# A change to a kernel

A Trainium2 kernel in raw Bass. Each change is traced through the code before it is run; then its result is given, and at the end why.

## The inputs

From the reference program:

~~~python
kernel_name = 'mk_decoder_preln_d2_seqx_r8_8986c2'
~~~

The reference program's inputs, by name, type and shape:

~~~text
x: float32 [4, 256, 256]
ctx_2048: float32 [4, 1601, 256]
L0_attn_Wq: float32 [2048, 256]
L0_attn_Wk: float32 [2048, 256]
L0_attn_Wv: float32 [2048, 256]
L0_attn_Wg: float32 [2048, 256]
L0_attn_Wo: float32 [256, 2048]
L0_attn_Ws1: float32 [16, 256]
L0_attn_Ws2: float32 [1024, 16]
L0_attn_bs2: float32 [1024]
L0_attn_g_norm_weight: float32 [128]
L0_xattn_q_w: float32 [256, 256]
L0_xattn_q_b: float32 [256]
L0_xattn_k_w: float32 [256, 256]
L0_xattn_k_b: float32 [256]
L0_xattn_v_w: float32 [256, 256]
L0_xattn_v_b: float32 [256]
L0_xattn_k_img_w: float32 [256, 256]
L0_xattn_k_img_b: float32 [256]
L0_xattn_v_img_w: float32 [256, 256]
L0_xattn_v_img_b: float32 [256]
L0_xattn_o_w: float32 [256, 256]
L0_xattn_o_b: float32 [256]
L0_xattn_norm_q_w: float32 [256]
L0_xattn_norm_k_w: float32 [256]
L0_xattn_norm_k_img_w: float32 [256]
L0_ffn_gate_w: float32 [256, 8]
L0_ffn_base_gate_up: float32 [256, 1024]
L0_ffn_base_down: float32 [512, 256]
L0_ffn_expert_gate_up: float32 [8, 256, 1024]
L0_ffn_expert_down: float32 [8, 512, 256]
L1_attn_W_attn: float32 [256, 768]
L1_attn_W_proj: float32 [256, 256]
L1_attn_lambda_q1: float32 [256]
L1_attn_lambda_k1: float32 [256]
L1_attn_lambda_q2: float32 [256]
L1_attn_lambda_k2: float32 [256]
L1_ffn_gate_w: float32 [704, 256]
L1_ffn_up_w: float32 [704, 256]
L1_ffn_down_w: float32 [256, 704]
L1_ffn_gate_s: float32 [704]
L1_ffn_up_s: float32 [704]
L1_ffn_down_s: float32 [256]
~~~

## The kernel

This version passes the check below. Parts that the changes do not touch are left out, as marked.

~~~python
from contextlib import ExitStack
import numpy as np
import concourse.bass as bass
from concourse import mybir
F32 = mybir.dt.float32
BF16 = mybir.dt.bfloat16
I32 = mybir.dt.int32
U32 = mybir.dt.uint32
ALU = mybir.AluOpType
ACT = mybir.ActivationFunctionType
AX = mybir.AxisListType
P = 128
B, T, D = 4, 256, 256
NT = B * T // P
DC = D // P
TB = T // P
HEADS = 16
CTX = 1601
IMG = 257
TXT = CTX - IMG
BANK = 512
DK = 128
# ... lines 23 to 27 left out
HD = D // HEADS
K_PARTS = (0, 1, 0, 2, 1, 0)
Q_PARTS = (0, 0, 1, 0, 1, 2)
STACK = HD * len(K_PARTS)
UNIT = HEADS // DC
GROUP = 4
VW = HD + 1
# ... lines 35 to 38 left out
LAMBDA_INIT = 0.2
MASKED = -10000.0
LN_EPS = 1e-5
# ... lines 42 to 55 left out
        lo, hi = at[name]
# ... lines 57 to 67 left out
    aug = np.zeros((P, CTX), np.float32)
# ... lines 69 to 79 left out
    af = np.zeros((P, 3, T), np.float32)
    for j in range(3):
        k0 = (10 + j) * P
        k1 = min(k0 + P, CTX)
# ... lines 84 to 90 left out
    put("experts", np.tile(np.arange(EXPERTS, dtype=np.float32), (P, 1)))
# ... lines 92 to 94 left out
class Lane:
    def __init__(self, sem):
        self.sem, self.count, self.todo, self.seen = sem, 0, [], {}
    def wait(self, *after):
        for token in after:
            if token is None or token == ():
                continue
            if isinstance(token, list) or isinstance(token[0], (tuple, list)):
                self.wait(*token)
                continue
            sem, n = token
            if self.seen.get(id(sem), 0) < n:
                self.seen[id(sem)] = n
                self.todo.append(lambda e, sem=sem, n=n: e.wait_ge(sem, n))
    def __call__(self, emit, *after):
        self.wait(*after)
        self.count += 1
        self.todo.append(lambda e: emit(e).then_inc(self.sem, 1))
        return (self.sem, self.count)
    def dma(self, out, in_, done, *after):
        self.wait(*after)
        done[1] += 16
        self.todo.append(lambda e: e.dma_start(out, in_).then_inc(done[0], 16))
        return (done[0], done[1])
# ... lines 119 to 121 left out
class Ring:
    def __init__(self, buffers):
        self.buffers, self.free, self.n = buffers, [()] * len(buffers), 0
        self.held = [False] * len(buffers)
    def ready(self):
        return not self.held[self.n % len(self.buffers)]
    def take(self):
        i = self.n % len(self.buffers)
        assert not self.held[i]
        self.held[i] = True
        self.n += 1
        return i, self.buffers[i], self.free[i]
    def give(self, i, *tokens):
        self.held[i] = False
        self.free[i] = list(tokens)
def build(nc, a, out, layers=6, start=0):
    whole = ExitStack()
    with whole:
        sem_n = [0]
        def sem(name):
            return whole.enter_context(nc.semaphore(name))
        pe, act, dve, pool, sp = (Lane(sem(f"{n}_done")) for n in ("pe", "act", "dve", "pool", "sp"))
        lanes = (pe, act, dve, pool, sp)
        banks = [whole.enter_context(nc.psum_tensor(f"bank{i}", [P, 2, BANK], F32)) for i in range(4)]
        bank = [banks[i // 2][:, i % 2, :] for i in range(8)]
        all_dma = []
        def dma_sem(name):
            s = [sem(name), 0]
            all_dma.append(s)
            return s
        def barrier():
            marks = [(l.sem, l.count) for l in lanes if l.count] + [tuple(s) for s in all_dma if s[1]]
            for l in lanes:
                l.wait(*marks)
            for s in all_dma:
                free_sems.append(s)
            all_dma.clear()
        free_sems = []
        def load_sem(name):
            if free_sems:
                s = free_sems.pop()
                all_dma.append(s)
                return s
            return dma_sem(name)
        def alloc(ctx, name, shape, dt=F32):
            return ctx.enter_context(nc.sbuf_tensor(name, shape, dt))
        x = alloc(whole, "x", [P, NT, D])
        hT = alloc(whole, "hT", [P, DC, B * T])
        ident = alloc(whole, "ident", [P, P])
        ident_bf = alloc(whole, "ident_bf", [P, P], BF16)
        magic = 0x5F3759DF
        at, _ = const_layout()
        def const(name):
            lo, hi = at[name]
# ... lines 176 to 179 left out
        id_in = act.dma(ident[:], const("ident"), s_id)
        x_ready = [x_in] * NT
        id_bf = pool(lambda e: e.tensor_copy(ident_bf[:], ident[:]), id_in)
        def rsqrt(lane, y, v, t, *after):
            k = lane(lambda e: e.tensor_scalar(t.bitcast(I32), v.bitcast(I32), 1, None,
                                               ALU.logical_shift_right), *after)
            k = lane(lambda e: e.tensor_scalar(y.bitcast(I32), t.bitcast(I32), -1.0, float(magic),
                                               ALU.mult, ALU.add), k)
            for _ in range(3):
                k = lane(lambda e: e.scalar_tensor_tensor(t, y, -0.5, y, ALU.mult, ALU.mult), k)
# ... lines 190 to 225 stand in the diff
                    return alloc(ctx, "gsa_" + name, shape, dt)
                HT = HEADS * DK
                G8 = 8
                wq, wk, wv, wg = (sb(n, [P, DC, HT]) for n in ("wq", "wk", "wv", "wg"))
                wo = sb("wo", [P, HEADS, D])
                ws1 = sb("ws1", [P, DC, RANK])
                ws2 = sb("ws2", [P, HEADS * SLOTS])
                u = sb("u", [P, T])
# ... lines 234 to 240 stand in the diff
                enz = sb("enz", [P, TB, HEADS * SLOTS])
                v = sb("v", [P, TB, HT])
# ... lines 243 to 245 left out
                aT = Ring([sb(f"aT{i}", [P, 3 * P]) for i in range(2)])
                w2T = Ring([sb(f"w2T{i}", [P, 3 * P]) for i in range(2)])
                sm = Ring([sb(f"sm{i}", [P, TB, BANK]) for i in range(2)])
# ... lines 249 to 255 stand in the diff
                ogT = Ring([sb(f"ogT{i}", [P, HEADS, P]) for i in range(1)])
                loads = {}
                def load(lane, key, dst, src):
                    loads[key] = lane.dma(dst, src, load_sem(f"gsa_{key}"))
# ... lines 260 to 263 left out
                loads["ws2"] = sp.dma(ws2[0:RANK + 1, :], a["Ws2T"], load_sem("gsa_ws2"), zero_ws2)
# ... lines 265 to 269 left out
                load(act, "causal", causal[:], const("causal"))
                load(sp, "wg", wg[:], a["WgT"].rearrange("(c p) n -> p c n", p=P))
                load(sp, "wo", wo[:], a["WoT"].rearrange("(h p) n -> p h n", p=P))
# ... lines 273 to 280 stand in the diff
                back = Ring(bank[5:8])
                state = {"ok_free": (), "es_free": (), "v_free": (), "u_free": one_u}
# ... lines 283 to 358 left out
                def scores(b, g, info):
                    cols = slice(b * T, (b + 1) * T)
                    hr = h_ready[b * TB:(b + 1) * TB]
                    def project(h):
# ... lines 363 to 373 left out
                        H = DK // 2
                        def wide(tab, lo, hi):
                            return tab[lo:hi, :].unsqueeze(1).broadcast_to([hi - lo, 2, T])
                        k1 = dve(lambda e, b1=b1, p3=p3: e.tensor_tensor(b1[:], p3, wide(cos, 0, P), ALU.mult), t, f1, loads["cos"])
                        k2 = dve(lambda e, b2=b2, p3=p3: e.tensor_tensor(b2[0:H], p3[H:P], wide(sin, H, P), ALU.mult), t, f2, loads["sin"])
                        k3 = dve(lambda e, b2=b2, p3=p3: e.tensor_tensor(b2[H:P], p3[0:H], wide(sin, 0, H), ALU.mult), t)
                        front.give(j, k3)
                        qi, qb, qf = qk.take()
# ... lines 382 to 385 left out
                    def score(h, qi, qb, ready):
                        j, ps, free = front.take()
                        def mm(e, ps=ps):
                            e.matmul(ps[:, 0:T], qb[:, 1, 0:P], qb[:, 0, :], start=True, stop=True)
                            return e.matmul(ps[:, T:T + P], qb[:, 1, P:T], qb[:, 0, P:T], start=True, stop=True)
# ... lines 391 to 397 stand in the diff
                        o = (h % G8) * SLOTS
                        hs = slice(h * SLOTS, (h + 1) * SLOTS)
# ... lines 400 to 431 left out
                    k1 = dve(lambda e: e.tensor_reduce(ssb[:, :, g * G8:(g + 1) * G8], v4, AX.X, ALU.add), x_, ssf)
                    k2 = pool(lambda e: e.tensor_tensor(sbuf[:], sbuf[:], enz[:, :, hs], ALU.mult), k1)
                    info.update(sm=(si, sbuf, k2), ssum=(ssi, ssb), ssum_ready=k1, esT=state["esT"], v=state["v"])
                    yield
                def outputs(b, g, info):
# ... lines 437 to 442 left out
                    for hp in range(g * G8 // 2, (g + 1) * G8 // 2):
                        o = (hp - g * G8 // 2) * P
                        j, ps, free = back.take()
                        def turn(e, ps=ps, o=o):
                            for i in range(TB):
                                m = e.transpose(ps[:, i * P:(i + 1) * P], sbuf[:, i, o:o + P], ident[:])
                            return m
# ... lines 450 to 489 left out
                                m = e.matmul(o1, wb[:, T:T + P], v[:, 1, vs], start=False, stop=True)
                            return m
# ... lines 492 to 502 stand in the diff
                        back.give(j, k)
                        tg.give(ti, k)
# ... lines 505 to 507 left out
                    if g == HEADS // G8 - 1:
                        state["es_free"] = (pe.sem, pe.count)
                        state["v_free"] = (pe.sem, pe.count)
# ... lines 511 to 518 left out
                        for i in range(TB):
# ... lines 520 to 525 left out
                            for h4 in range(0, HEADS, 4):
                                j, ps, free = back.take()
                                def turn(e, ps=ps, i=i, h4=h4):
                                    for h in range(4):
                                        m = e.transpose(ps[:, h * P:(h + 1) * P], ogb[:, i, (h4 + h) * DK:(h4 + h + 1) * DK], ident[:])
                                    return m
# ... lines 532 to 543 left out
                            ogT.give(oi, t)
                            n_ = b * TB + i
# ... lines 546 to 551 stand in the diff
                for b in range(B):
                    for g in range(HEADS // G8):
# ... lines 554 to 569 left out
                for _ in pending:
                    pass
                barrier()
# ... lines 573 to 579 stand in the diff
            dram = nc.dram_tensor(f"{tag}_q_parts", (3, D, B * T), BF16, kind="Internal").ap()
            done = load_sem(f"{tag}_qparts")
# ... lines 582 to 584 left out
        class Attention:
            def __init__(self, ctx, tag, queries, keys, scale, tiles, chunks, sets, masked=False):
# ... lines 587 to 589 left out
                def sb(name, shape, dt=F32):
                    return alloc(ctx, f"{tag}_{name}", shape, dt)
# ... lines 592 to 597 left out
                self.k_sem = [load_sem(f"{tag}_kst{i}") for i in range(2)]
                self.q_sem = [load_sem(f"{tag}_qst{i}") for i in range(2)]
                self.n_sem = [load_sem(f"{tag}_neg{i}") for i in range(2)]
                self.vaug = Ring([sb(f"vaug{i}", [P, self.nk, HEADS, VW]) for i in range(2)])
                self.parts = Ring([sb("parts0", [P, 3, DC, keys], BF16)])
                self.pw_sem = load_sem(f"{tag}_kparts")
# ... lines 604 to 607 left out
                self.neg = sb("neg", [P, TB, 2, 3, UNIT], BF16)
                self.negT = Ring([sb(f"negT{i}", [2 * 3 * UNIT, TB, P], BF16) for i in range(2)])
                self.e = Ring([sb(f"e{i}", [P, GROUP, T]) for i in range(3)])
# ... lines 611 to 618 stand in the diff
                aug = sb("aug", [P, keys])
# ... lines 620 to 630 stand in the diff
            def store_k(self, b, pi, parts, *after):
                for c in range(DC):
# ... lines 633 to 635 left out
            def load_unit(self, b, c):
                ki, kb, kf = self.kst.take()
                qi, qb, qf = self.qst.take()
# ... lines 639 to 641 left out
                for s, p in enumerate(Q_PARTS):
                    q_in = sp.dma(qb[s * HD:(s + 1) * HD],
                                  self.q_dram[p, c * P:(c + 1) * P, b * T:(b + 1) * T].rearrange("(h r) t -> r h t", r=HD),
                                  self.q_sem[qi], self.q_stored, qf)
                self.units[b, c] = dict(ki=ki, kb=kb, k_in=k_in, qi=qi, qb=qb, q_in=q_in)
            def maxima(self, b, c):
                u = self.units[b, c]
                kb, qb = u["kb"], u["qb"]
# ... lines 650 to 684 left out
                if self.masked:
                    u["em"] = self.em.take()
                    emi, emb, emf = u["em"]
# ... lines 688 to 694 stand in the diff
                def turn(e, psb=psb):
                    for i in range(TB):
                        m = e.transpose(psb[0:rows, i * P:(i + 1) * P], neg[:, i, 0:S].rearrange("p s q h -> p (s q h)"), ident_bf[:])
                    return m
# ... lines 699 to 703 left out
                for s in range(3 * S):
                    n_in = sp.dma(qb[STACK + s:STACK + s + 1], nb[s * UNIT:(s + 1) * UNIT].rearrange("h i t -> h (i t)"),
                                  self.n_sem[u["qi"]], r)
# ... lines 707 to 713 stand in the diff
                work = [(hg, n) for hg in range(UNIT // GROUP) for n in range(self.nk)]
                pend = None
                acc = {}
                def sums(hg, n, ei, eb, ready):
                    if n == 0:
                        acc[hg] = self.acc_bank.take()
                    aj, ps, afree = acc[hg]
                    rows, use = self.tiles[n][1], self.tiles[n][2]
                    def mm(e, ps=ps, n=n, eb=eb, hg=hg):
                        for (r0, r1, s, first, last) in use:
                            for h in range(GROUP):
                                m = e.matmul(ps[32 * h:32 * h + VW, s * T:(s + 1) * T], vb[r0:r1, n, c * UNIT + hg * GROUP + h, :],
                                             eb[r0:r1, h, :], start=first, stop=last, skip_group_check=True)
                        return m
# ... lines 728 to 734 stand in the diff
                    pen = self.masked and n >= 10
                    def mm(e, bb=bb, hg=hg, k0=k0, rows=rows, pen=pen, n=n):
# ... lines 737 to 745 left out
                    t = pe(mm, u["n_in"], u["k_in"], self.kst_aug[u["ki"]], free, self.pen_ready if pen else None)
                    ei, eb, ef = self.e.take()
# ... lines 748 to 753 stand in the diff
                    last = t
                    yield
                self.kst.give(u["ki"], last)
                self.qst.give(u["qi"], last)
                sums(*pend)
                yield
            def finish(self, b, c, hg, aj, ps, t):
                S = self.sets
# ... lines 762 to 767 stand in the diff
                        m = e.transpose(fp[:, n * P:(n + 1) * P], sbuf[:, n * P:(n + 1) * P], ident[:])
                    return m
                t = pe(turn, k, free)
                self.accs.give(si, t)
# ... lines 772 to 779 stand in the diff
                pa = self.part_att[:, 0:S * TB]
                if self.masked:
# ... lines 782 to 786 left out
                    k = dve(lambda e: e.tensor_tensor(pa, pa, f4[:, :, :, 0:VW], ALU.add), k, t)
                    self.work.give(j, k)
# ... lines 789 to 796 stand in the diff
                    k = dve(lambda e: e.tensor_tensor(dst, f4[:, :, :, 0:HD], rb, ALU.mult), k, af)
                    self.work.give(j, k)
                    self.pa_free = k
                else:
                    k = dve(lambda e: e.tensor_tensor(pa[:, :, :, 0:HD], f4[:, :, :, 0:HD], rb, ALU.mult), k)
# ... lines 802 to 810 stand in the diff
                        if c == 0:
                            yield from prep(b)
                        while not (self.kst.ready() and self.qst.ready()):
                            yield "held"
                        self.load_unit(b, c)
                        for _ in range(self.delay):
                            yield
# ... lines 818 to 823 stand in the diff
                for _ in self.maxima(0, 0):
# ... lines 825 to 843 stand in the diff
                j, ps, free = A.work.take()
                def turn(e, ps=ps, i=i):
                    for c in range(DC):
                        m = e.transpose(ps[:, c * P:(c + 1) * P], ab[:, i, c * P:(c + 1) * P], ident[:])
                    return m
                t = pe(turn, ready, free)
# ... lines 850 to 856 stand in the diff
                    for c in range(DC):
                        m = e.matmul(ps[:, 0:D], tb[:, c, i * P:(i + 1) * P], wo[:, c, :], start=(c == 0), stop=(c == DC - 1))
                    return m
                t = pe(mm, cps, wo_ready, free)
                n = b * TB + i
                k = x_ready[n]
                if bias is not None:
# ... lines 864 to 869 stand in the diff
            mixed = TXT - TXT // P * P
            tiles.append((TXT // P * P, mixed + 1, [(0, mixed, 0, False, True), (mixed, mixed + 1, 1, True, False)]))
# ... lines 872 to 875 left out
            with ExitStack() as qctx:
                work = Ring(bank[5:8])
# ... lines 878 to 881 left out
                sq = alloc(qctx, "xa_sq", [P, D])
# ... lines 883 to 885 left out
                sq_ = load_sem("xa_wq")
# ... lines 887 to 903 left out
                done = []
                for n in range(NT):
                    k1 = dve(lambda e, n=n: e.scalar_tensor_tensor(q[:, n, :], q[:, n, :], sr[:, n:n + 1], nq[:], ALU.mult, ALU.mult), k, q_in)
                    j, ps, free = work.take()
                    def turn(e, ps=ps, n=n):
                        for c in range(DC):
                            m = e.transpose(ps[:, c * P:(c + 1) * P], q[:, n, c * P:(c + 1) * P], ident[:])
                        return m
# ... lines 912 to 920 left out
                barrier()
            with ExitStack() as ctx:
# ... lines 923 to 925 left out
                A.attT = Ring([sb("attT", [P, DC, T])])
                A.pace, A.delay = 3.6, 16
                wkv = [sb(f"wkv{s}", [P, DC, 2 * D]) for s in range(2)]
                wo = sb("wo", [P, DC, D])
                bo = sb("bo", [P, D])
                bkv = [sb(f"bkv{s}", [P, 2 * D]) for s in range(2)]
                nk = [sb(f"nk{s}", [P, D]) for s in range(2)]
                sw = load_sem("xa_w")
# ... lines 934 to 939 left out
                w_in = sp.dma(wo[:], a["xa_o_w"].rearrange("(c p) n -> p c n", p=P), sw)
                NKT = len(tiles)
                ctxT = Ring([sb("ctxT", [P, DC, CTX])])
                c_sem = [load_sem(f"xa_ctxT{i}") for i in range(1)]
# ... lines 944 to 949 left out
                def prep(b):
                    ci, cb, cf = ctxT.take()
                    c_in = act.dma(cb[:], a["ctxT_split"][b].rearrange("(c p) k -> p c k", p=P), c_sem[ci], cf)
                    vi, vb, vf = A.vaug.take()
                    ks, vs = [], []
                    for n, (k0, rows, use) in enumerate(tiles):
# ... lines 956 to 972 left out
                        yield
                    ctxT.give(ci, t)
                    A.v_of[b] = (vi, vb, vs)
# ... lines 976 to 987 stand in the diff
                                m = e.transpose(ps[:, c * P:c * P + rows], kk[0:rows, n, c * P:(c + 1) * P], ident[0:rows, 0:rows])
                            return m
# ... lines 990 to 996 left out
                        done.append(kd)
                        yield
# ... lines 999 to 1007 stand in the diff
            tiles = [(n * P, P, [(0, P, 0, n == 0, n == TB - 1)]) for n in range(TB)]
            with ExitStack() as ctx:
# ... lines 1010 to 1012 left out
                A.attT = Ring([sb("attT", [P, DC, T])])
                A.pace, A.delay = 6.0, 6
                w = sb("w", [P, DC, 3 * D])
                wp = sb("wp", [P, DC, D])
# ... lines 1017 to 1023 left out
                s_l, s_w = load_sem("da_l"), load_sem("da_w")
# ... lines 1025 to 1028 left out
                w_in = sp.dma(w[:], a["W_attn_heads"].rearrange("(c p) n -> p c n", p=P), s_w)
                wp_ready = pool(lambda e: e.tensor_scalar(wp[:], wp[:], 1.0 - LAMBDA_INIT, None, ALU.mult), w_in)
# ... lines 1031 to 1040 left out
                qf = Ring([sb(f"qf{i}", [P, BANK]) for i in range(2)])
                r1 = Ring([sb(f"r1{i}", [P, BANK]) for i in range(2)])
                done = []
                for c in range(DC):
                    for f in range(0, B * T, BANK):
# ... lines 1046 to 1051 left out
                        qi, qb, qfr = qf.take()
# ... lines 1053 to 1061 left out
                def prep(b):
                    pi, pb, pf = A.parts.take()
                    done = []
                    for c in range(DC):
                        j, ps, free = A.work.take()
                        def mm(e, ps=ps, c=c):
                            for d in range(DC):
                                m = e.matmul(ps[:, 0:T], w[:, d, D + c * P:D + (c + 1) * P], hT[:, d, b * T:(b + 1) * T],
                                             start=(d == 0), stop=(d == DC - 1))
                            return m
                        t = pe(mm, w_in, h_ready, free)
                        ri, rb, rf = r1.take()
                        pp = [pb[:, i, c, :] for i in range(3)]
                        kr, kd = split(ps[:, 0:T], *pp, rb[:, 0:T], [rf, pf], t)
                        A.work.give(j, kr)
                        r1.give(ri, kd)
                        done.append(kd)
                        yield
                    A.store_k(b, pi, pb, done)
                    vi, vb, vf = A.vaug.take()
                    vs = []
                    for i in range(TB):
                        j, ps, free = A.work.take()
                        def mm(e, ps=ps, i=i):
                            for d in range(DC):
                                m = e.matmul(ps[:, 0:D], hT[:, d, (b * TB + i) * P:(b * TB + i + 1) * P], w[:, d, 2 * D:3 * D],
                                             start=(d == 0), stop=(d == DC - 1))
                            return m
                        t = pe(mm, free)
                        k = dve(lambda e, ps=ps, i=i: e.tensor_copy(vb[:, i, :, 0:HD], ps[:, 0:D].rearrange("p (h w) -> p h w", h=HEADS)),
                                t, vf, A.v_ones[vi])
                        A.work.give(j, k)
                        vs.append(k)
# ... lines 1095 to 1103 stand in the diff
            full = CTX // P
            tiles = [(n * P, P, [(0, P, 0, n == 0, False)]) for n in range(full)]
            tiles.append((full * P, CTX - full * P, [(0, CTX - full * P, 0, False, True)]))
            chunks = [(0, 401), (401, 801), (801, 1201), (1201, CTX)]
            with ExitStack() as q_ctx:
                qp = alloc(q_ctx, "ca_qp", [P, 3, DC, B * T], BF16)
                r1 = [alloc(q_ctx, f"ca_qr{i}", [P, B * T]) for i in range(DC)]
                done = []
# ... lines 1112 to 1115 left out
                barrier()
            with ExitStack() as ctx:
# ... lines 1118 to 1125 left out
                after = sb("after", [P, 3, T])
                hid = Ring([sb(f"hid{i}", [P, TB, HEADS, VW]) for i in range(2)])
                A.hid_of = {}
                A.bias_ready = dve(lambda e: e.memset(A.masked_bias[:], MASKED))
                s_c = load_sem("ca_c")
                with ExitStack() as q_ctx:
# ... lines 1132 to 1137 left out
                    k1 = pool(lambda e: e.tensor_copy(A.pen_q[:].rearrange("p i k -> p (i k)"), pq[:]), c_in)
                    k2 = pool(lambda e: e.tensor_copy(A.pen_k[:].rearrange("p i k -> p (i k)"), pk[:]), c_in)
                    A.pen_ready = [k1, k2]
                    barrier()
                ctxT = Ring([sb("ctxT", [P, DC, CTX])])
                r1 = Ring([sb("r1", [P, CTX])])
# ... lines 1144 to 1150 stand in the diff
                    act.dma(wb[:, 0:full, :], a["ctx"][b, 0:full * P, :].rearrange("(n p) d -> p n d", p=P), v_sem, wf)
                    v_in = act.dma(wb[0:CTX - full * P, full, :], a["ctx"][b, full * P:CTX, :], v_sem)
                    pi, pb, pf = A.parts.take()
                    done = []
                    for c in range(DC):
                        ri, rb, rf = r1.take()
                        pp = [pb[:, i, c, :] for i in range(3)]
# ... lines 1158 to 1164 stand in the diff
                    k = pool(lambda e: e.tensor_copy(vb[:, 0:full, :, 0:HD], wb[:, 0:full, :].rearrange("p n (h w) -> p n h w", h=HEADS)),
                             v_in, vf, A.v_ones[vi])
                    k2 = pool(lambda e: e.tensor_copy(vb[0:CTX - full * P, full, :, 0:HD],
# ... lines 1168 to 1174 stand in the diff
                        j, ps, free = A.work.take()
                        def mm(e, ps=ps, i=i):
                            for n in range(3):
                                rows = tiles[10 + n][1]
                                m = e.matmul(ps[:, 0:W], after[0:rows, n, i * P:(i + 1) * P],
                                             vb[0:rows, 10 + n].rearrange("p h w -> p (h w)"), start=(n == 0), stop=(n == 2))
                            return m
                        t = pe(mm, k, k2, c_in, free)
                        k3 = dve(lambda e, ps=ps, i=i: e.tensor_copy(hb[:, i].rearrange("p h w -> p (h w)"), ps[:, 0:W]), t, hf)
                        A.work.give(j, k3)
                        ks.append(k3)
# ... lines 1186 to 1200 stand in the diff
                def sb(name, shape, dt=F32):
                    return alloc(ctx, "moe_" + name, shape, dt)
# ... lines 1203 to 1205 left out
                s_g = load_sem("moe_gate")
# ... lines 1207 to 1210 left out
                w_sem = [load_sem(f"moe_w{i}") for i in range(3)]
# ... lines 1212 to 1217 left out
                tg = Ring([sb(f"tg{i}", [P, BANK]) for i in range(3)])
                hm = Ring([sb(f"hm{i}", [P, IC, BANK]) for i in range(2)])
                ring = Ring(bank[0:6])
# ... lines 1221 to 1240 left out
                for n in range(NT):
                    k1 = dve(lambda e, n=n: e.max(top[:, n, :], pr[:, n, :]), k)
# ... lines 1243 to 1323 left out
                barrier()
        def feed_forward(h_ready):
            with ExitStack() as ctx:
                def sb(name, shape, dt=F32):
                    return alloc(ctx, "ffn_" + name, shape, dt)
# ... lines 1329 to 1332 left out
                s_w, s_s = load_sem("ffn_w"), load_sem("ffn_s")
# ... lines 1334 to 1347 left out
                for i in range(I1C):
                    k1 = pool(lambda e, i=i, r=size[i]: e.tensor_scalar(wd[0:r, i, :], wd[0:r, i, :], sc[0:r, i:i + 1], None, ALU.mult), gh_ready, w_in)
                    wr.append(pool(lambda e, i=i, r=size[i]: e.tensor_tensor(wd[0:r, i, :], wd[0:r, i, :], ds[0:r, :], ALU.mult), k1))
                tg = Ring([sb(f"tg{i}", [P, BANK]) for i in range(3)])
                hm = [sb(f"hm{i}", [P, I1C, BANK]) for i in range(2)]
                ring = Ring(bank[0:6])
                yring = Ring(bank[6:8])
                for half in range(2):
# ... lines 1356 to 1376 left out
                    for n in range(BANK // P):
# ... lines 1378 to 1385 left out
                        x_ready[m_] = dve(lambda e, ps=ps, m_=m_: e.tensor_tensor(x[:, m_, :], x[:, m_, :], ps[:, 0:D], ALU.add), t, x_ready[m_])
                        yring.give(j, x_ready[m_])
# ... lines 1388 to 1394 stand in the diff
            stored = sp.dma(o_v[:, n:n + 2, :], x[:, n:n + 2, :], s_out, x_ready[n], x_ready[n + 1])
        sp.wait(stored)
# ... lines 1397 to 1406 left out
def arrays_of(i):
    f = {k: np.asarray(v) for k, v in i.items()}
    ctx = f["ctx_2048"]
    half = D // HEADS // 2
    W = f["L1_attn_W_attn"]
    C = D // 2
    q1, k1, q2, k2 = (W[:, n * C:(n + 1) * C].reshape(D, HEADS, half) for n in range(4))
# ... lines 1414 to 1449 left out
~~~

## The check

Each version is built for the chip and then run in the instruction-level simulator with its race detector on. The run must end, and the outputs must be finite and agree with the reference within bounds. A version can fail by a data race, a semaphore race, a deadlock, NaN or inf, wrong values, a read of memory that it has not written, or a refusal by the build. The simulator fills memory that was never written with NaN and refuses most reads of bytes that still belong to an earlier tile. The race detector takes semaphore waits and drains, with what follows from them, as order. Queue order serves between TensorE's matmuls and transposes, except in the row-tile case below; on another engine it does not order a compute instruction's write after an earlier compute instruction's read, whatever the distance. It also counts as data races, when nothing orders them, two engines on one PSUM bank and 32-partition quadrant, reads included; two matmuls from different row tiles of one tiling mode into one bank and quadrant; and two Pool instructions in which different Q7 cores both read or both write the same 16 partitions, the cores being counted from each operand's start partition. A wait on an engine's compute instruction covers its earlier compute instructions. Most reads of SBUF or PSUM bytes last written under another tensor's name are refused, padding included.

## Change 1, to the kernel above

~~~diff
--- before.py
+++ after.py
@@ -190,36 +190,44 @@
                 k = lane(lambda e: e.tensor_tensor(t, t, v, ALU.mult), k)
                 k = lane(lambda e: e.scalar_tensor_tensor(y, t, 1.5, y, ALU.add, ALU.mult), k)
             return k
-        def layernorm(tag):
-            with ExitStack() as ctx:
-                stats = alloc(ctx, f"{tag}_stats", [P, NT, 6])
-                mv = alloc(ctx, f"{tag}_mv", [P, NT, 2])
-                var = alloc(ctx, f"{tag}_var", [P, NT])
-                tmp = alloc(ctx, f"{tag}_tmp", [P, NT])
-                rstd = alloc(ctx, f"{tag}_rstd", [P, NT])
-                h = alloc(ctx, f"{tag}_h", [P, NT, D])
-                k = [dve(lambda e, i=i: e.bn_stats(stats[:, i, :], x[:, i, :]), x_ready[i])
-                     for i in range(NT)]
-                k = [dve(lambda e, i=i: e.bn_aggr(mv[:, i, :], stats[:, i, :]), k[i])
-                     for i in range(NT)]
-                k = dve(lambda e: e.tensor_scalar(var[:], mv[:, :, 1], LN_EPS, None, ALU.add), k)
-                k = rsqrt(dve, rstd[:], var[:], tmp[:], k)
-                ring = Ring(bank[:4])
-                done = [None] * NT
-                for i in range(NT):
-                    n = dve(lambda e, i=i: e.tensor_scalar(h[:, i, :], x[:, i, :], mv[:, i, 0:1],
-                                                           rstd[:, i:i + 1], ALU.subtract, ALU.mult), k)
-                    j, ps, free = ring.take()
-                    def turn(e, i=i, ps=ps):
-                        for c in range(DC):
-                            m = e.transpose(ps[:, c * P:(c + 1) * P], h[:, i, c * P:(c + 1) * P], ident[:])
-                        return m
-                    t = pe(turn, n, id_in, free)
-                    done[i] = act(lambda e, i=i, ps=ps: e.copy(
-                        hT[:, :, i * P:(i + 1) * P], ps[:, 0:D].rearrange("p (c t) -> p c t", c=DC)), t)
-                    ring.give(j, done[i])
-                barrier()
-            return done
+        stats = alloc(whole, "stats", [P, NT, 6])
+        mv = alloc(whole, "mv", [P, NT, 2])
+        var, rtmp, rstd = (alloc(whole, n, [P, NT]) for n in ("var", "rtmp", "rstd"))
+        h_ring = Ring([alloc(whole, f"h{i}", [P, D]) for i in range(2)])
+        normed = [None] * NT
+        rstd_free = [None]
+        def norm_stats(lo, hi):
+            k = [dve(lambda e, i=i: e.bn_stats(stats[:, i, :], x[:, i, :]), x_ready[i]) for i in range(lo, hi)]
+            k = [dve(lambda e, i=i: e.bn_aggr(mv[:, i, :], stats[:, i, :]), k) for i in range(lo, hi)]
+            k = dve(lambda e: e.tensor_scalar(var[:, lo:hi], mv[:, lo:hi, 1], LN_EPS, None, ALU.add), k)
+            return rsqrt(dve, rstd[:, lo:hi], var[:, lo:hi], rtmp[:, lo:hi], k)
+        def norm_tile(i, stat, ring):
+            hi_, h, hf = h_ring.take()
+            n = dve(lambda e: e.tensor_scalar(h[:], x[:, i, :], mv[:, i, 0:1], rstd[:, i:i + 1], ALU.subtract, ALU.mult), stat, hf)
+            yield
+            yield
+            j, ps, free = ring.take()
+            def turn(e):
+                for c in range(DC):
+                    m = e.transpose(ps[:, c * P:(c + 1) * P], h[:, c * P:(c + 1) * P], ident[:])
+                return m
+            t = pe(turn, n, id_in, free)
+            h_ring.give(hi_, t)
+            normed[i] = act(lambda e: e.copy(hT[:, :, i * P:(i + 1) * P], ps[:, 0:D].rearrange("p (c t) -> p c t", c=DC)), t)
+            ring.give(j, normed[i])
+            yield
+        def normed_ahead(b, ring):
+            stat = norm_stats(b * TB, (b + 1) * TB)
+            yield
+            yield
+            for i in range(b * TB, (b + 1) * TB):
+                yield from norm_tile(i, stat, ring)
+        def norm_all():
+            ring = Ring(bank[:4])
+            stat = norm_stats(0, NT)
+            for i in range(0, NT, 2):
+                for _ in zip(norm_tile(i, stat, ring), norm_tile(i + 1, stat, ring)):
+                    pass
         def slot_attention(h_ready):
             with ExitStack() as ctx:
                 def sb(name, shape, dt=F32):
@@ -234,7 +242,6 @@
                 gw = sb("gw", [P, 1])
                 cos, sin = sb("cos", [P, T]), sb("sin", [P, T])
                 causal = sb("causal", [P, 3 * P])
-                causal_s = sb("causal_s", [P, 3 * P])
                 ones = causal[:, P:2 * P]
                 esT = sb("esT", [P, HEADS // 2, T])
                 es = sb("es", [P, TB, HEADS * SLOTS])
@@ -249,7 +256,6 @@
                 mx, ssum = sb("mx", [P, TB, G8]), Ring([sb(f"ssum{i}", [P, TB, HEADS]) for i in range(2)])
                 qz = Ring([sb(f"qz{i}", [P, 2, T]) for i in range(2)])
                 tg = clip = Ring([sb(f"tg{i}", [P, BANK]) for i in range(2)])
-                sq = Ring([sb("sq0", [P, BANK])])
                 ss = Ring([sb("ss0", [P, TB, HEADS])])
                 og = Ring([sb("og0", [P, TB, HT])])
                 rr, rt, rv = sb("rr", [P, TB, HEADS]), sb("rt", [P, TB, HEADS]), sb("rv", [P, TB, HEADS])
@@ -273,8 +279,6 @@
                 load(act, "gw", gw[:], a["gw"])
                 wo_ready = pool(lambda e: e.tensor_scalar(wo[:], wo[:], gw[:, 0:1], 0.5, ALU.mult, ALU.mult),
                                 loads["wo"], loads["gw"])
-                scaled = pool(lambda e: e.tensor_scalar(causal_s[:], causal[:], float(np.float32(DK ** -0.5)), None,
-                                                        ALU.mult), loads["causal"])
                 qz_zero = [pool(lambda e, z=z: e.memset(z[:], 0.0)) for z in qz.buffers]
                 front = Ring(bank[0:3])
                 okb = bank[3:5]
@@ -391,7 +395,8 @@
                         t = pe(mm, ready, free)
                         qk.give(qi, t)
                         ai, ab, af = aT.take()
-                        r = dve(lambda e, ps=ps, ab=ab: e.tensor_tensor(ab[:], ps[:, 0:3 * P], causal_s[:], ALU.mult), t, af, scaled)
+                        r = dve(lambda e, ps=ps, ab=ab: e.scalar_tensor_tensor(
+                            ab[:], ps[:, 0:3 * P], float(np.float32(DK ** -0.5)), causal[:], ALU.mult, ALU.mult), t, af, loads["causal"])
                         front.give(j, r)
                         return ai, ab, r
                     def slot(h, ai, ab, ready):
@@ -492,11 +497,11 @@
                         t = pe(mm, ws[0][2], ws[1][2], info["v"], free)
                         for wi, _, _ in ws:
                             w2T.give(wi, t)
-                        qi, qb, qf = sq.take()
+                        qi, qb, qf = tg.take()
                         k = act(lambda e, ps=ps, qb=qb: e.activation(qb[:], ps, ACT.Square), t, qf)
                         r = dve(lambda e, qb=qb, hp=hp: e.tensor_reduce(
                             ssb[:, :, 2 * hp:2 * hp + 2], qb[:].rearrange("p (i s d) -> p i s d", i=TB, s=2), AX.X, ALU.add), k, ssf)
-                        sq.give(qi, r)
+                        tg.give(qi, r)
                         k = dve(lambda e, ps=ps, tb=tb, hp=hp: e.tensor_tensor(
                             ogb[:, :, hp * 2 * DK:(hp + 1) * 2 * DK], ps.rearrange("p (i n) -> p i n", i=TB),
                             tb[:].rearrange("p (i n) -> p i n", i=TB), ALU.mult), k, gated, ogf)
@@ -546,6 +551,7 @@
                             x_ready[n_] = dve(lambda e, ps=ps, n_=n_: e.tensor_tensor(x[:, n_, :], x[:, n_, :], ps[:, 0:D], ALU.add), t)
                             back.give(j, x_ready[n_])
                             yield
+                        yield from normed_ahead(b, back)
                         og.give(ogi, tail)
                         state["rr_free"] = tail
                 pending = None
@@ -573,7 +579,7 @@
         def split(ps, p0, p1, p2, r, free, *after):
             k0 = act(lambda e: e.copy(p0, ps), free, *after)
             k1 = dve(lambda e: e.tensor_tensor(r, ps, p0, ALU.subtract), k0, free)
-            k2 = pool(lambda e: e.tensor_copy(p1, r), k1, free)
+            k2 = dve(lambda e: e.tensor_copy(p1, r), k1, free)
             k3 = pool(lambda e: e.tensor_tensor(p2, r, p1, ALU.subtract), k2)
             return k1, k3
         def store_q(tag, parts, *after):
@@ -611,8 +617,9 @@
                 self.accs = Ring([sb(f"accs{i}", [P, BANK]) for i in range(2)])
                 self.rec = sb("rec", [P, 2 * TB, GROUP])
                 self.part_att = sb("part_att", [P, 2 * TB, GROUP, VW])
-                self.att = Ring([sb("att0", [P, TB, D])])
+                self.att = Ring([sb(f"att{i}", [P, TB, D]) for i in range(2)])
                 self.free_max = ()
+                self.att_of, self.att_ready = {}, {}
                 self.exp_banks = Ring([banks[0], banks[1]])
                 self.acc_bank = Ring([bank[4]])
                 self.work = Ring(bank[5:8])
@@ -620,11 +627,14 @@
                 lo = at["aug"][0]
                 row = STACK if sets == 2 else STACK + 6
                 aug_in = act.dma(aug[STACK:STACK + 3 * sets, :], a["consts"][row:row + 3 * sets, lo:lo + keys], load_sem(f"{tag}_aug"))
-                self.kst_aug = [pool(lambda e, t=t: e.tensor_copy(
-                    t[STACK:STACK + 3 * sets], aug[STACK:STACK + 3 * sets, :].unsqueeze(1).broadcast_to([3 * sets, UNIT, keys])),
-                    aug_in, (pool.sem, pool.count)) for t in self.kst.buffers]
-                self.v_ones = [pool(lambda e, t=t: e.memset(t[:], 1.0), self.kst_aug) for t in self.vaug.buffers]
+                aug_bf = sb("aug_bf", [P, keys], BF16)
+                rows = slice(STACK, STACK + 3 * sets)
+                aug_cast = dve(lambda e: e.tensor_copy(aug_bf[rows], aug[rows]), aug_in)
+                self.kst_aug = [act.dma(t[rows], aug_bf[rows].unsqueeze(1).broadcast_to([3 * sets, UNIT, keys]),
+                                        load_sem(f"{tag}_aug{i}"), aug_cast) for i, t in enumerate(self.kst.buffers)]
+                self.v_ones = [pool(lambda e, t=t: e.memset(t[:], 1.0)) for t in self.vaug.buffers]
                 self.acc_zero = dve(lambda e: e.memset(bank[4], 0.0))
+                self.side = []
                 self.units = {}
                 self.k_in_dram = {}
                 self.v_of = {}
@@ -688,7 +698,8 @@
                     k_ = act(lambda e: e.activation(emb[:], negf[:, :, 0, :], ACT.Exp, bias=self.masked_bias[:, 0:1], scale=self.scale), u["top_ready"], emf, self.bias_ready)
                     u["em_ready"] = k_
                     self.free_max = [k, k_]
-                yield
+                for _ in range(4):
+                    yield
                 rows = S * 3 * UNIT
                 j, ps, free = self.work.take()
                 psb = ps.bitcast(BF16)
@@ -707,7 +718,7 @@
                 self.negT.give(ni, n_in)
                 u["n_in"] = n_in
                 yield
-            def exps(self, b, c, finish):
+            def exps(self, b, c):
                 u = self.units[b, c]
                 kb, qb = u["kb"], u["qb"]
                 vb, v_ready = self.v_of[b][1], self.v_of[b][2]
@@ -728,7 +739,8 @@
                     t = pe(mm, ready, v_ready, afree, self.acc_zero)
                     self.e.give(ei, t)
                     if n == self.nk - 1:
-                        finish(b, c, hg, aj, ps, t)
+                        self.side.append(self.finish(b, c, hg, aj, ps, t))
+                        self.step()
                 for hg, n in work:
                     k0, rows, _ = self.tiles[n]
                     j, bb, free = self.exp_banks.take()
@@ -748,6 +760,7 @@
                     x_ = act(lambda e, bb=bb, eb=eb, rows=rows: e.activation(
                         eb[0:rows].rearrange("p h t -> p (h t)"), bb[0:rows].rearrange("p a b -> p (a b)"), ACT.Exp, scale=self.scale), t, ef)
                     self.exp_banks.give(j, x_)
+                    yield
                     if pend:
                         sums(*pend)
                     pend = (hg, n, ei, eb, x_)
@@ -762,6 +775,8 @@
                 si, sbuf, sf = self.accs.take()
                 k = dve(lambda e, ps=ps: e.tensor_copy(sbuf[:, 0:S * T], ps[:, 0:S * T]), t, sf)
                 self.acc_bank.give(aj, k)
+                for _ in range(3):
+                    yield
                 j, fp, free = self.work.take()
                 def turn(e):
                     for n in range(S * TB):
@@ -772,8 +787,8 @@
                 f4 = fp[:, 0:S * T].rearrange("p (n h w) -> p n h w", n=S * TB, h=GROUP)
                 rec = self.rec[:, 0:S * TB, :]
                 if hg == 0 and c == 0:
-                    self.att_of = self.att.take()
-                ai, ab, af = self.att_of
+                    self.att_of[b] = self.att.take()
+                ai, ab, af = self.att_of[b]
                 cols = slice(c * P + hg * GROUP * HD, c * P + (hg + 1) * GROUP * HD)
                 dst = ab[:, :, cols].rearrange("p i (h w) -> p i h w", h=GROUP)
                 rb = rec.unsqueeze(3).broadcast_to([P, S * TB, GROUP, HD])
@@ -789,8 +804,9 @@
                     k = dve(lambda e: e.reciprocal(rec, pa[:, :, :, HD]), k)
                     k = dve(lambda e: e.tensor_tensor(dst, pa[:, :, :, 0:HD], rb, ALU.mult), k, af)
                     self.pa_free = k
-                    self.em.give(u["em"][0], k)
-                    self.att_ready = k
+                    if hg == UNIT // GROUP - 1:
+                        self.em.give(u["em"][0], k)
+                    self.att_ready[b] = k
                     return
                 k = dve(lambda e: e.reciprocal(rec, f4[:, :, :, HD]), t, self.pa_free)
                 if S == 1:
@@ -802,9 +818,13 @@
                     self.work.give(j, k)
                     k = pool(lambda e: e.tensor_tensor(dst, pa[:, 0:TB, :, 0:HD], pa[:, TB:2 * TB, :, 0:HD], ALU.add), k, af)
                     self.pa_free = k
-                self.att_ready = k
+                self.att_ready[b] = k
             pa_free = ()
-            def drive(self, prep, deliver):
+            def step(self):
+                for g in list(self.side):
+                    if next(g, "end") == "end":
+                        self.side.remove(g)
+            def drive(self, prep, deliver, early=None):
                 order = [(b, c) for b in range(B) for c in range(DC)]
                 def background():
                     for b, c in order[1:]:
@@ -818,6 +838,8 @@
                         yield from self.maxima(b, c)
                         ready.add((b, c))
                 ready = set()
+                if early:
+                    early(0)
                 for _ in prep(0):
                     pass
                 self.load_unit(0, 0)
@@ -825,19 +847,25 @@
                     pass
                 bg = background()
                 for n, (b, c) in enumerate(order):
+                    if early and c == 0 and b + 1 < B:
+                        early(b + 1)
                     owed = 0.0
-                    for _ in self.exps(b, c, self.finish):
-                        owed += self.pace
+                    for _ in self.exps(b, c):
+                        self.step()
+                        owed += self.pace / 2
                         while owed >= 1:
                             owed -= 1
                             if next(bg, None) == "held":
                                 owed = 0.0
                     while n + 1 < len(order) and order[n + 1] not in ready:
-                        next(bg)
+                        next(bg, None)
                     if c == DC - 1:
-                        deliver(b)
+                        self.vaug.give(self.v_of[b][0], (pe.sem, pe.count))
+                        self.side.append(deliver(b))
+                while self.side:
+                    self.step()
         def to_columns(A, ab, ai, ready, wo, wo_ready, b, bias=None):
-            aT, j0 = A.attT, None
+            aT = A.attT
             ti, tb, tf = aT.take()
             cps = []
             for i in range(TB):
@@ -850,7 +878,9 @@
                 cp = dve(lambda e, ps=ps, i=i: e.tensor_copy(tb[:, :, i * P:(i + 1) * P], ps[:, 0:D].rearrange("p (c t) -> p c t", c=DC)), t, tf)
                 A.work.give(j, cp)
                 cps.append(cp)
+                yield
             A.att.give(ai, t)
+            yield
             for i in range(TB):
                 j, ps, free = A.work.take()
                 def mm(e, ps=ps, i=i):
@@ -864,6 +894,7 @@
                     k = pool(lambda e, n=n: e.tensor_tensor(x[:, n, :], x[:, n, :], bias, ALU.add), k, wo_ready)
                 x_ready[n] = dve(lambda e, ps=ps, n=n: e.tensor_tensor(x[:, n, :], x[:, n, :], ps[:, 0:D], ALU.add), t, k)
                 A.work.give(j, x_ready[n])
+                yield
             aT.give(ti, t)
         def cross_attention(h_ready):
             tiles = [(n * P, P, [(0, P, 0, n == 0, False)]) for n in range(TXT // P)]
@@ -976,12 +1007,20 @@
                     k = dve(lambda e: e.tensor_scalar(k_sv[:], k_ss[:], 1.0 / D, RMS_EPS, ALU.mult, ALU.add), state["sq"])
                     state["s_free"] = k
                     k = rsqrt(dve, k_sr[:], k_sv[:], k_st[:], k)
+                    for _ in range(4):
+                        yield
                     pi, pb, pf = A.parts.take()
                     done = []
-                    for n, (k0, rows, use) in enumerate(tiles):
-                        for (r0, r1_, s, _, _) in use:
+                    def scale(n):
+                        for (r0, r1_, s, _, _) in tiles[n][2]:
                             k1 = dve(lambda e, n=n, r0=r0, r1_=r1_, s=s: e.scalar_tensor_tensor(
                                 kk[r0:r1_, n, :], kk[r0:r1_, n, :], k_sr[r0:r1_, n:n + 1], nk[s][r0:r1_], ALU.mult, ALU.mult), k)
+                        return k1
+                    scaled = [scale(0), scale(1)]
+                    for n, (k0, rows, use) in enumerate(tiles):
+                        if n + 2 < len(tiles):
+                            scaled.append(scale(n + 2))
+                        k1 = scaled[n]
                         j, ps, free = A.work.take()
                         def turn(e, ps=ps, n=n, rows=rows):
                             for c in range(DC):
@@ -999,9 +1038,11 @@
                     state["kk_free"] = t
                     A.store_k(b, pi, pb, done)
                 def deliver(b):
-                    ai, ab, _ = A.att_of
-                    A.vaug.give(A.v_of[b][0], (pe.sem, pe.count))
-                    to_columns(A, ab, ai, A.att_ready, wo, w_in, b, bo[:])
+                    for _ in range(6):
+                        yield
+                    ai, ab, _ = A.att_of[b]
+                    yield from to_columns(A, ab, ai, A.att_ready[b], wo, w_in, b, bo[:])
+                    yield from normed_ahead(b, A.work)
                 A.drive(prep, deliver)
                 barrier()
         def diff_attention(h_ready):
@@ -1095,9 +1136,11 @@
                         yield
                     A.v_of[b] = (vi, vb, vs)
                 def deliver(b):
-                    ai, ab, _ = A.att_of
-                    A.vaug.give(A.v_of[b][0], (pe.sem, pe.count))
-                    to_columns(A, ab, ai, A.att_ready, wp, wp_ready, b)
+                    for _ in range(6):
+                        yield
+                    ai, ab, _ = A.att_of[b]
+                    yield from to_columns(A, ab, ai, A.att_ready[b], wp, wp_ready, b)
+                    yield from normed_ahead(b, A.work)
                 A.drive(prep, deliver)
                 barrier()
         def context_attention(h_ready):
@@ -1144,7 +1187,7 @@
                 cv = Ring([sb("cv", [P, full + 1, D])])
                 t_sem, v_sem = load_sem("ca_ctxT"), load_sem("ca_cv")
                 W = HEADS * VW
-                def prep(b):
+                def early(b):
                     ci, cb, cf = ctxT.take()
                     t_in = act.dma(cb[:], a["ctxT"][b].rearrange("(c p) k -> p c k", p=P), t_sem, cf)
                     wi, wb, wf = cv.take()
@@ -1158,7 +1201,6 @@
                         kr, kd = split(cb[:, c, :], *pp, rb[:], [rf, pf], t_in)
                         r1.give(ri, kd)
                         done.append(kd)
-                        yield
                     ctxT.give(ci, kr)
                     A.store_k(b, pi, pb, done)
                     vi, vb, vf = A.vaug.take()
@@ -1168,7 +1210,8 @@
                                                       wb[0:CTX - full * P, full, :].rearrange("p (h w) -> p h w", h=HEADS)), v_in)
                     cv.give(wi, k, k2)
                     A.v_of[b] = (vi, vb, [k, k2])
-                    yield
+                def prep(b):
+                    _, vb, (k, k2) = A.v_of[b]
                     hi_, hb, hf = hid.take()
                     ks = []
                     for i in range(TB):
@@ -1186,15 +1229,17 @@
                         yield
                     A.hid_of[b] = (hi_, hb, ks)
                 def deliver(b):
-                    ai, ab, _ = A.att_of
-                    A.vaug.give(A.v_of[b][0], (pe.sem, pe.count))
+                    for _ in range(6):
+                        yield
+                    ai, ab, _ = A.att_of[b]
                     for i in range(TB):
                         n = b * TB + i
                         x_ready[n] = pool(lambda e, n=n, i=i: e.tensor_tensor(x[:, n, :], x[:, n, :], ab[:, i, :], ALU.add),
-                                          x_ready[n], A.att_ready)
+                                          x_ready[n], A.att_ready[b])
                     A.att.give(ai, x_ready[n])
-                    hid.give(A.hid_of[b][0], A.att_ready)
-                A.drive(prep, deliver)
+                    hid.give(A.hid_of[b][0], A.att_ready[b])
+                    yield from normed_ahead(b, A.work)
+                A.drive(prep, deliver, early)
                 barrier()
         def experts(h_ready):
             with ExitStack() as ctx:
@@ -1388,7 +1433,9 @@
                 barrier()
         phases = (slot_attention, cross_attention, experts, diff_attention, context_attention, feed_forward)
         for n, phase in list(enumerate(phases))[start:layers]:
-            phase(layernorm(f"ln{n}"))
+            if n == start or phases[n - 1] is experts:
+                norm_all()
+            phase(list(normed))
         s_out = dma_sem("s_out")
         o_v = out.rearrange("(n p) d -> p n d", p=P)
         for n in range(0, NT, 2):
~~~

### Trace

1. Hunks in order.
- `layernorm` goes, with its trailing `barrier()`. `norm_stats`, `norm_tile`, `normed_ahead` and `norm_all` arrive, with `stats`, `mv`, `var`, `rtmp`, `rstd`, `h0` and `h1` in `whole`, and banks 0-3 in `norm_all`.
- Slot attention: `causal_s`, `scaled` and `sq` go. The mask multiply becomes `scalar_tensor_tensor`, the squares take a `tg` slot, and `normed_ahead(b, back)` is added.
- `split`: the p1 cast moves from Pool to DVE.
- `Attention`: a second `att` buffer; dicts `att_of`, `att_ready`; `aug_bf` with two DMAs into `kst`; `v_ones` loses a wait; list `side`.
- `maxima`: four yields. `exps`: one more yield per work item. `finish` becomes a generator, and `em.give` happens once.
- `drive`: `step`, `early`, the `vaug` give. `to_columns` becomes a generator.
- Cross, diff and context: scale prefetch, `deliver` generators, context `early`.
- Driver: `norm_all` at the start and after `experts`.

2. `norm_all` by hand. `zip(norm_tile(0..), norm_tile(1..))`: round 1 takes h0 and h1 and emits the two DVE subtractions. Round 3 takes bank 0, transposes, gives h0 and emits the ACT copy, then does the same for tile 1 on bank 1. Round 4 ends the first generator; the second is parked at its last yield with nothing left to emit. Tiles 0..7 use banks 0,1,2,3,0,1,2,3. The h slots alternate, and each rewrite waits on `hf`, the PE token. All eight tiles are emitted.

3. Are the statistics safe when rewritten? Within one phase each batch slice is written once, except that `norm_all` is followed by slot attention's `normed_ahead`. There `bn_stats` waits on `x_ready[i]`, a later DVE add, and that wait covers the earlier DVE reads of `stats`, `mv` and `rstd`. After experts the same holds, through the later attention token. Other phases are separated by a `barrier()`. Closed.

4. The removed barrier. At the end of `norm_all` the last copies from banks 0-3 are tiles 4..7, ACT counts 5..8. PE's furthest ACT wait there is tile 7's `free`, which is tile 3's copy, count 4. Slot attention then builds a fresh ring, `front = Ring(bank[0:3])`, with `free = ()`. For b=0, `hr = h_ready[0:2]` names only ACT counts 1 and 2. If a PE write into bank 0 carries only `hr`, it is unordered with ACT's read of tile 4 there, and a PSUM conflict follows.

5. Can that be decided? Any PE wait on a slot-phase ACT compute instruction covers all eight copies, since those come earlier on ACT. Slot keys (`u`, `es`, `esT`) come before scores are used, and lines 283 to 358, which choose their banks and waits, are left out. So are lines 363 to 373, which hold the full wait list of `project`. If the keys go through `back` (banks 5-7) and an ACT exponential precedes `project`, the order exists; if they start in `front`, it may not. This stays open as the chief risk.

6. After experts, `norm_all` precedes diff attention. Banks 0-3 are there the `exp_banks`, used only after `prep(0)`, whose `pe(mm, w_in, h_ready, free)` waits on the whole list. All eight copies are covered. Closed by that line.

7. `hT` rewritten early: in slot attention, `normed_ahead(b, back)` sits in the last-group branch, after batch b's output matmuls. The ACT write waits on a PE transpose, and a wait on PE covers earlier matmul reads of those columns. Diff's `prep(b)` was emitted before `deliver(b)`. Phases hold `list(normed)`, a copy, so later token changes do not leak in.

8. `tg` reuse. Per head pair the gate takes one slot and the square the other; `tg.give(qi, r)` precedes `tg.give(ti, k)`. Size [P, 512] matches the old `sq0`. The clip takes are in lines left out, so a take across a yield cannot be checked. The Square waits on `qf`, so the data are ordered.

9. The mask multiply: one PSUM input, one SBUF input, an immediate. The Trainium skill's PSUM page allows VectorE one tensor input from PSUM. The wait becomes `loads["causal"]`, which covers the bytes read. Legal.

10. `split`: DVE k2 waits on k1 and `free`; Pool k3 waits on k2, which also covers k1's write of r. The next write of r waits on kd = k3, which follows k2. Closed.

11. `kst_aug`: STACK = 16·6 = 96, so rows 96..98 or 96..101. The aug DMA writes exactly those rows, `aug_cast` reads them after `aug_in`, and each DMA into `kst` has its own semaphore and waits on the cast. Both sides are bf16, so the ACT queue needs no cast. PE waits on `self.kst_aug[u["ki"]]`. The `v_ones` memsets touch different buffers, both starting at partition 0, so the cores do not overlap.

12. `finish` timing, diff, nk=2: the last sums of hg 0 appends and steps once (bank 4 is copied and given), then three more yields complete it before hg 1's last sums two work items later. For hg 1, step 2 is `exps`' final yield, and steps 3 and 4 fall in the next unit. `deliver` is appended after it and spends six yields first, so `att_ready[b]` is final when read. `em.give` at hg 1 releases after both readers.

13. Overlap of delivers: diff's takes 6 + about 5 + 2 + 6 steps, 19, against about 22 steps per batch, so `h_ring`, `att` (two) and `attT` stay available. `while self.side` drains the end, before the `barrier()`.

14. Context `early`: early(0), then early(1) before exps(0,0). `vaug` holds b and b+1, and b-1 was given at the end of exps(b-1,1). `ctxT.give(ci, kr)`: k1 follows ACT's k0, so both readers are covered. `t_sem` and `v_sem` DMAs wait on the previous consumers. `prep(b)` finds `A.v_of[b]` already set, because (b-1,1) must be loaded before it. Where `store_k` puts batch b+1 in DRAM is left out.

15. Can it hang? Tokens always name instructions already emitted, and each lane runs in order, so no cycle of waits forms. `next(bg, None)` ends because `kst` was given before that loop.

16. Space: about 2.4 KiB persistent, 2 KiB for `att`, 3.2 KiB for `aug_bf`; slot attention loses 3.5 KiB. The totals cannot be formed.

17. Weighing: the only serious suspicion is step 4, a bank race on 0-2 at the start of slot attention, which the left-out lines either cause or prevent. Everything else printed closes. The riskiest new access that does close is ACT's early write of `hT`, ordered by `t = pe(turn, n, id_in, free)`. The forecast is a narrow pass, with a PSUM data race as the likeliest failure.

Verdict before the run: it passes the check (chance of passing: 57 in 100).

### Result

The version failed with a data race.

~~~text
PsumBankConflict: PSUM bank conflict (core 0): PE WRITE(bank0) and the earlier Activation READ(bank0) both use PSUM bank 0, partitions 0-31, and nothing orders them: the earlier instruction is Activation instruction #6 and engine PE is only synchronized with Activation instructions through #5.
Prior Instruction I-755 : ACT TensorCopy wait:S[pe_done]>=5 out=[dt.float32@hT_set+512:[[2048, 128], [1024, 2], [1, 128]]] in=[dt.float32@bank0_set:[[1024, 128], [1, 256]]]  update:S[act_done]++1
Current Instruction I-10888 :  PE Matmult wait:S[gsa_ws1]>=16 out=[dt.float32@bank0_set:[[1024, 16], [1, 256]]] in=[dt.float32@hT_set:[[2048, 128], [1, 256]], dt.float32@gsa_ws1_set:[[32, 128], [1, 16]]] start_tensor_calc=True stop_tensor_calc=False tile_size=(128, 32) tile_position=(0, 0) 
~~~

## Trying a fix

Step 4. The read from bank0 into hT+512 is tile 4's copy, Activation instruction #6; "through #5" is tile 3's. I-10888, writing bank0 after gsa_ws1, is the unordered PE write. norm_all must supply the order for every bank; one PE wait on normed[-1] does.

~~~diff
--- before.py
+++ after.py
@@ -229,4 +229,5 @@
                 for _ in zip(norm_tile(i, stat, ring), norm_tile(i + 1, stat, ring)):
                     pass
+            pe.wait(normed[-1])
         def slot_attention(h_ready):
             with ExitStack() as ctx:
~~~

normed[-1] is tile 7's copy, the last of the eight on ACT, so every later PE write into banks 0-3 follows all the copies. Tile 7 is emitted before the wait is appended, and its own inputs come earlier, so no cycle forms. The wait takes no space and also serves the call after experts. The remaining risk is a second fault in later phases, such as the clip's use of tg or the early store_k, which the first stop hid. Chance of passing: 77 in 100.

The patched version passed the check.

The pass confirms that a PE wait on tile 7's copy closes the race and that no second fault shows in this check; the patched version was not run on a chip. It cures the fault, and gives up the overlap of PE's next work with ACT's last copies. "norm_all must supply the order" is too strong: tokens in the `free` of `front` and of `okb`'s users could carry it too.

## Why change 1 failed

The check sets the deciding rule: two engines on one PSUM bank and quadrant need an order, reads included. Before the change, the `barrier()` at the end of `layernorm` gave it. The Trainium skill's PSUM page says that the hardware does not arbitrate: an overlap raises `PSUM_COLLISION` and spoils the read. A chip can give wrong results if the two overlap.

The trace in hindsight. Steps 4 and 5 met the right place, and step 17 weighed it wrongly. Step 4's pair and its numbers hold; the message's count is higher by one, likely because it also counts the `ident` DMA that ACT issues. Step 5 then left open whether some later wait covers the copies, and step 17 forecast "a narrow pass".

The printed code leaned the other way. The change removes the only printed order, and safety needed a further PE wait covering ACT's copies that no printed line supplies before the first use of `front`. Step 5 had one only as a supposition, with the keys in `back`. The printed `front.give(j, k3)` shows that `project` uses banks 0 to 2; the matmul that failed, on `ws1`, stands in lines left out.

Step 6 is limited to `exp_banks` and `prep(0)`. It did not visit diff attention's earlier query loop, whose PSUM lines are not printed. In the patched version the wait stands inside `norm_all`, so it covers that entry too.

To carry over. When a change removes a barrier between phases that each build a new `Ring` over the same PSUM banks, check that the new phase's first access to each bank is ordered, directly or through other waits, after the old phase's last accesses by other engines. Waits on a slice of that phase's results cover only the slice and what came before it.
